# A change to a kernel

A Trainium2 kernel in raw Bass. Each change is traced through the code before it is run; then its result is given, and at the end why.

## The inputs

The reference program's inputs, by name, type and shape:

~~~text
L0_attn_x: float32 [1, 2048, 128]
L0_attn_W_disp: float32 [128, 256]
L0_attn_W_val: float32 [128, 128]
L0_attn_rel_pos_emb: float32 [64, 16]
L0_attn_W_strain: float32 [16, 16]
L0_attn_W_pos: float32 [16, 16]
L0_attn_W_bond: float32 [16, 1]
L0_attn_W_dmg: float32 [16, 16]
L0_attn_b_dmg: float32 [16]
L0_attn_W_dmg_out: float32 [16, 1]
L0_attn_b_dmg_out: float32 [1]
L0_attn_W_cproj: float32 [128, 128]
L0_ffn_m1: float32 [128, 64]
L0_ffn_m2: float32 [64, 8, 64]
L0_ffn_mb: float32 [8, 64]
L0_ffn_w1: float32 [128, 8, 64]
L0_ffn_w2: float32 [64, 8, 128]
L0_ffn_b2: float32 [128]
L1_attn_in_proj_w: float32 [512, 128]
L1_attn_out_proj_w: float32 [128, 256]
L1_attn_conv_w_f: float32 [256, 4]
L1_attn_conv_b_f: float32 [256]
L1_attn_x_proj_w_f: float32 [40, 256]
L1_attn_dt_proj_w_f: float32 [256, 8]
L1_attn_dt_proj_b_f: float32 [256]
L1_attn_A_log_f: float32 [256, 16]
L1_attn_D_f: float32 [256]
L1_attn_conv_w_r: float32 [256, 4]
L1_attn_conv_b_r: float32 [256]
L1_attn_x_proj_w_r: float32 [40, 256]
L1_attn_dt_proj_w_r: float32 [256, 8]
L1_attn_dt_proj_b_r: float32 [256]
L1_attn_A_log_r: float32 [256, 16]
L1_attn_D_r: float32 [256]
L1_ffn_Wg: float32 [128, 128]
L1_ffn_bg: float32 [128]
L1_ffn_We: float32 [8, 128, 128]
L1_ffn_be: float32 [8, 128]
L2_attn_in_proj_w: float32 [384, 128]
L2_attn_in_proj_b: float32 [384]
L2_attn_out_proj_w: float32 [128, 128]
L2_attn_out_proj_b: float32 [128]
L2_attn_Qp_w: float32 [64, 128]
L2_attn_Qp_b: float32 [64]
L2_attn_Kp_w: float32 [64, 128]
L2_attn_Kp_b: float32 [64]
L2_attn_Vp_w: float32 [128, 128]
L2_attn_Vp_b: float32 [128]
L2_attn_lam: float32 []
L2_attn_ff1_w: float32 [512, 128]
L2_attn_ff1_b: float32 [512]
L2_attn_ff2_w: float32 [128, 512]
L2_attn_ff2_b: float32 [128]
L2_attn_ln1_g: float32 [128]
L2_attn_ln1_b: float32 [128]
L2_attn_ln2_g: float32 [128]
L2_attn_ln2_b: float32 [128]
L2_ffn_w1_w: float32 [512, 128]
L2_ffn_w1_s: float32 [512]
L2_ffn_w2_w: float32 [512, 128]
L2_ffn_w2_s: float32 [512]
L2_ffn_h1_w: float32 [512, 512]
L2_ffn_h1_s: float32 [512]
L2_ffn_h2_w: float32 [512, 512]
L2_ffn_h2_s: float32 [512]
L2_ffn_w3_w: float32 [128, 512]
L2_ffn_w3_s: float32 [128]
L3_attn_w_qkv: float32 [384, 128]
L3_attn_w_o: float32 [128, 128]
L3_ffn_w_gate: int32 [384, 128]
L3_ffn_w_up: int32 [384, 128]
L3_ffn_w_down: int32 [128, 384]
~~~

## The kernel

This version passes the check below. Parts that the changes do not touch are left out, as marked.

~~~python
from contextlib import ExitStack
import concourse.bass as bass
from concourse import mybir
P = 128
T = 2048
TB = T // P
C = 128
CH = 512
NCH = T // CH
F32 = mybir.dt.float32
BF16 = mybir.dt.bfloat16
I32 = mybir.dt.int32
ALU = mybir.AluOpType
ACT = mybir.ActivationFunctionType
AX = mybir.AxisListType.X
# ... lines 16 to 18 left out
        self.eng, self.sem, self.n, self.base = eng, sem, 0, 0
# ... lines 20 to 32 left out
    def sb(self, name, shape, dt=F32):
        return self.ctx.enter_context(self.nc.sbuf_tensor(f"{self.tag}_{name}", shape, dt))
    def sem(self, name):
        return self.ctx.enter_context(self.nc.semaphore(f"{self.tag}_{name}"))
# ... lines 37 to 40 left out
    g.X = r.sb("x", [P, TB, C])
    g.hT = r.sb("hT", [C, T])
    g.ident = r.sb("ident", [P, P])
    g.ones = r.sb("ones", [P, P])
    g.eps = r.sb("eps", [P, 1])
    g.ps = ctx.enter_context(nc.psum_tensor("ps", [P, 8 * CH], F32))
# ... lines 47 to 62 left out
def layernorm_transpose(nc, g, tag, load=None, src=None, affine=None, natural=None, transposed=True):
    src = g.X if src is None else src
    with ExitStack() as ctx:
# ... lines 66 to 73 left out
        steps, var_ready, std_ready = r.sem("steps"), r.sem("var_ready"), r.sem("std_ready")
# ... lines 75 to 78 left out
        with nc.Block() as block:
# ... lines 80 to 85 left out
            def _(dve):
# ... lines 87 to 90 left out
                for b in range(TB):
                    last = dve.bn_aggr(mv[:, b, :], st[:, b, :])
# ... lines 93 to 103 left out
                for b in range(0, TB, 2):
                    ins = dve.tensor_scalar(xn[:, b, :], src[:, b, :], mv[:, b, 0:1], rs[:, b:b + 1], ALU.subtract, ALU.mult)
# ... lines 106 to 126 left out
            def _(pe):
                for b in range(TB if transposed else 0):
                    pe.wait_ge(norm_ready if b % 2 == 0 or affine is not None else norm_act, b // 2 + 1 if affine is None else TB // 2)
                    last = pe.transpose(g.ps[:, b * P:(b + 1) * P], xn[:, b, :], g.ident[:, :])
                    if b % 4 == 3:
                        last.then_inc(tr_ready, 1)
def bond_attention(nc, g, I):
    NH, HS, BD, W = 16, 8, 16, 64
    HH = P // BD
# ... lines 136 to 146 left out
    with ExitStack() as ctx:
# ... lines 148 to 259 left out
        L = r.sb("logits", [P, 2 * GPP, CH])
        E = r.sb("exps", [P, 4, W, HH])
        mx = r.sb("maxima", [P, 4, HH])
# ... lines 263 to 272 left out
        maxd, expd = r.sem("max_done"), r.sem("exp_done")
# ... lines 274 to 295 left out
        with nc.Block() as block:
# ... lines 297 to 393 left out
            def _(dve):
# ... lines 395 to 414 left out
                def logits(gi):
                    p = gi // GPP
                    if p >= 2 and gi % GPP == 0:
                        dve.wait_ge(filled, use("l", p - 2, LB - 1) + 1)
                    dve.wait_ge(tanh_done, gi + 1)
                    dve.wait_ge(reduced, TPG * (gi + 1))
                    dve.scalar_tensor_tensor(L[:, gi % (2 * GPP), :], th[:, gi % 2, :], -5.0, bank(3), ALU.mult,
                                             ALU.add).then_inc(logit_done, 1)
# ... lines 423 to 483 left out
                for s in range(NT):
# ... lines 485 to 496 left out
                    for c in range(4):
                        d = 16 * dg + 4 * c + n
                        ins = dve.scalar_tensor_tensor(out[:, c, :], src[:, c, :], pos[:, d:d + 1], bank(1), ALU.add, ALU.subtract)
# ... lines 500 to 521 left out
            def _(act):
                def exps(p):
                    act.wait_ge(emptied, use("l", p, LB - 1) + 1)
                    act.activation(E[:, :, :, :], E[:, :, :, :], ACT.Exp).then_inc(expd, 1)
                def a_of_t_sbuf(p):
# ... lines 527 to 530 left out
                    act.activation(atb[:, p % 2, :], A[:, hf, 0, PAD + q * CH:PAD + (q + 1) * CH], ACT.Identity,
                                   bias=nbd[:, :]).then_inc(atb_ready, 1)
# ... lines 533 to 550 left out
            def _(sp):
                sp.wait_ge(band_zeroed, 16 * 8)
                for p in range(NPH):
                    sp.wait_ge(expd, p + 1)
# ... lines 555 to 557 left out
                    for s in range(2):
                        dst = bass.AP(band.tensor, (p % 2 * 4 * P + s * W) * UB * HH + HH,
                                      [[(UB + 1) * HH, W], [P * UB * HH, 4], [1, W * HH]])
                        sp.dma_start(dst, E[s * W:(s + 1) * W, :, :, :].rearrange("p b d h -> p b (d h)")).then_inc(written, 16)
# ... lines 562 to 568 left out
def masked_ffn(nc, g, I):
    D1, D2, DL = 8, 64, 64
    DF = D1 * D2
    KC = DF // P
    with ExitStack() as ctx:
# ... lines 574 to 579 left out
        pri = r.sb("pri", [P, D2])
        lr = r.sb("lr", [DL + 1, T])
        def load(sp, s):
# ... lines 583 to 587 left out
            sp.dma_start(b2[:, :], I["L0_ffn_b2"].rearrange("(a c) -> a c", a=1).broadcast_to([P, C])).then_inc(s, 16)
            return 6
        layernorm_transpose(nc, g, "ln1", load)
        mx = r.sb("mx", [P, 2, D1])
        px = r.sb("px", [P, 2, D1])
        eq = r.sb("eq", [P, 2, DF])
        pr = r.sb("pr", [P, 2, DF])
        mid = r.sb("mid", [P, 2, DF])
        midT = r.sb("midT", [P, 2, DF])
        lr_ps, lr_sb, const, steps = r.sem("lr_in_psum"), r.sem("lr_copied"), r.sem("const_ready"), r.sem("steps")
        lgt, up, hot, tied, act_ready = r.sem("logits_in_psum"), r.sem("mid_in_psum"), r.sem("equal_found"), r.sem("priority_ready"), r.sem("mid_masked")
        tr, mt, yps, xad, eqd = r.sem("mid_transposed"), r.sem("midT_copied"), r.sem("y_in_psum"), r.sem("x_added"), r.sem("logits_read")
        xb = r.sem("x_biased")
        with nc.Block() as block:
            @block.gpsimd
            def _(pool):
                pool.iota(pri[:, :], [[-1, D2]], base=D2, channel_multiplier=0, allow_small_or_imprecise_dtypes=True).then_inc(const, 1)
                pool.tensor_tensor(g.X[:, :, :], g.X[:, :, :], b2[:, :].unsqueeze(1).broadcast_to([P, TB, C]), ALU.add).then_inc(xb, 1)
                pool.wait_ge(const, 2)
                for b in range(TB):
                    pool.wait_ge(hot, b + 1)
                    if b >= 2:
                        pool.wait_ge(act_ready, b - 1)
                    pool.tensor_tensor(pr[:, b % 2, :].rearrange("p (x y) -> p x y", x=D1), eq[:, b % 2, :].rearrange("p (x y) -> p x y", x=D1),
                                       pri[:, :].unsqueeze(1).broadcast_to([P, D1, D2]), ALU.mult).then_inc(tied, 1)
            @block.tensor
            def _(pe):
# ... lines 615 to 618 left out
                pe.wait_ge(const, 2)
                def logits(b):
                    if b >= 2:
                        pe.wait_ge(eqd, b - 1)
                    pe.matmul(g.ps[:, (b % 2) * CH:(b % 2 + 1) * CH], lr[:, b * P:(b + 1) * P], m2[:, :], start=True, stop=True).then_inc(lgt, 1)
                def middle(b):
                    if b >= 2:
                        pe.wait_ge(act_ready, b - 1)
                    pe.matmul(g.ps[:, (2 + b % 2) * CH:(3 + b % 2) * CH], g.hT[:, b * P:(b + 1) * P], w1[:, :], start=True, stop=True).then_inc(up, 1)
# ... lines 628 to 634 left out
                def last(b):
                    pe.wait_ge(mt, b + 1)
                    if b >= 2:
                        pe.wait_ge(xad, b - 1)
# ... lines 639 to 654 left out
            def _(act):
                act.wait_ge(lr_ps, 1)
                act.copy(lr[0:DL, :], g.ps[0:DL, 0:T]).then_inc(lr_sb, 1)
                for b in range(TB):
# ... lines 659 to 661 left out
                    act.copy(midT[:, b % 2, :], g.ps[:, (4 + b % 2) * CH:(5 + b % 2) * CH]).then_inc(mt, 1)
            @block.vector
            def _(dve):
                step = Steps(dve, steps)
                dve.memset(lr[DL:DL + 1, :], 1.0).then_inc(const, 1)
                grp = lambda ap: ap.rearrange("p (x y) -> p x y", x=D1)
                def mask(b):
                    lg = grp(g.ps[:, (b % 2) * CH:(b % 2 + 1) * CH])
                    dve.wait_ge(lgt, b + 1)
                    step(dve.tensor_reduce(mx[:, b % 2, :], lg, AX, ALU.max))
                    if b >= 2:
                        dve.wait_ge(tied, b - 1)
                    ins = dve.tensor_tensor(grp(eq[:, b % 2, :]), lg, mx[:, b % 2, :].unsqueeze(2).broadcast_to([P, D1, D2]), ALU.is_equal)
                    step(ins)
                    dve.nop().then_inc(hot, 1)
                    dve.nop().then_inc(eqd, 1)
# ... lines 678 to 687 left out
                def finish(b):
                    dve.wait_ge(yps, b + 1)
                    dve.tensor_tensor(g.X[:, b, :], g.X[:, b, :], g.ps[:, (6 + b % 2) * CH:(6 + b % 2) * CH + C], ALU.add).then_inc(xad, 1)
# ... lines 691 to 699 left out
def mamba(nc, g, I):
# ... lines 701 to 705 left out
    with ExitStack() as ctx:
# ... lines 707 to 740 left out
        with ExitStack() as ctx1:
# ... lines 742 to 748 left out
            ed, ud, ld_, steps, asteps, dtd = r1.sem("exp_done"), r1.sem("u_done"), r1.sem("ln_done"), r1.sem("steps"), r1.sem("act_steps"), r1.sem("dt_done")
            aready, stored = r1.sem("a_exp"), r1.sem("bc_stored")
            with nc.Block() as block:
# ... lines 752 to 758 left out
                def _(pe):
                    for h in range(HV):
                        for q in range(NCH):
                            mm = pe.matmul(g.ps[:, h * T + q * CH:h * T + (q + 1) * CH], win[:, h * P:(h + 1) * P],
                                           g.hT[:, q * CH:(q + 1) * CH], start=True, stop=True)
                        mm.then_inc(xps, 1)
                    pe.wait_ge(xcp, 2)
                    for i in range(2):
# ... lines 767 to 769 left out
                        for q in range(NCH):
# ... lines 771 to 775 left out
                        for h in range(HV):
                            for q in range(NCH):
# ... lines 778 to 781 left out
                def _(act):
                    act.activation(Al[:, :, :, :], Al[:, :, :, :], ACT.Exp).then_inc(aready, 1)
                    for h in range(HV):
                        act.wait_ge(xps, h + 1)
                        act.copy(xi[:, h, PADT:PADT + T], g.ps[:, h * T:(h + 1) * T]).then_inc(xcp, 1)
                    def copy_rows(i):
# ... lines 788 to 791 left out
                        act.copy(x3[:, :], g.ps[0:NB + R, 0:T]).then_inc(bccp, 1)
# ... lines 793 to 797 left out
                    for i in range(2):
                        for h in range(HV):
# ... lines 800 to 803 left out
                            act.activation(dtx[:, i, h, :], g.ps[:, h * T:(h + 1) * T], ACT.Relu, bias=bdt[:, i, h:h + 1]).then_inc(asteps, 1)
                            act.activation(e[:, h, :], g.ps[:, h * T:(h + 1) * T], ACT.Abs, bias=bdt[:, i, h:h + 1]).then_inc(vcp, 1)
                        for h in range(HV):
                            act.wait_ge(vcp, HV * i + h + 1)
                            act.activation(e[:, h, :], e[:, h, :], ACT.Exp, scale=-1.0).then_inc(ed, 1)
# ... lines 809 to 814 left out
                def _(dve):
                    step = Steps(dve, steps)
# ... lines 817 to 820 left out
                    for n in range(2 * HV):
# ... lines 822 to 825 left out
                        for k in range(1, KW):
                            ins = dve.scalar_tensor_tensor(xc[:, i, h, :], xi[:, h, at[k]:at[k] + T], cw[:, i, h, k:k + 1], xc[:, i, h, :],
                                                           ALU.mult, ALU.add)
                            if k < KW - 1:
                                step(ins)
                        ins.then_inc(convd, 1)
                    for i in range(2):
# ... lines 833 to 835 left out
                        for h in range(HV):
# ... lines 837 to 839 left out
                            step(dve.scalar_tensor_tensor(u[:, h, :], u[:, h, :], 1.0, e[:, h, :], ALU.subtract, ALU.subtract))
                            step(dve.tensor_tensor(dt[:, i, h, :], dt[:, i, h, :], u[:, h, :], ALU.subtract))
# ... lines 842 to 852 left out
        with ExitStack() as ctx2:
# ... lines 854 to 864 left out
            accd, y_read, s1 = r2.sem("accumulated"), r2.sem("y_read"), r2.sem("steps")
# ... lines 866 to 881 left out
            with nc.Block() as block:
                @block.sync
                def _(sp):
                    for k in range(M // HV):
                        gr, i, half, n, h = place(HV * k)
                        at = slice(half * TH, (half + 1) * TH)
                        if k >= NBS:
                            sp.wait_ge(dbd, HV * (k - NBS + 1))
                        sp.dma_start(Bs[:, k % NBS, :], bcd[i, n, at].unsqueeze(0).broadcast_to([P, TH])).then_inc(b_loaded[k % NBS], 16)
                        if k >= NCS:
                            wait_weighed(sp, HV * (k - NCS + 1))
                        sp.dma_start(Cs[:, k % NCS, :], bcd[i, NS + n, at].unsqueeze(0).broadcast_to([P, TH])).then_inc(c_loaded[k % NCS], 16)
# ... lines 894 to 916 left out
                def _(act):
                    for m in range(M):
# ... lines 919 to 923 left out
                        act.activation(hpair(m), dt[:, i, h, half * TH:(half + 1) * TH], ACT.Exp,
                                       scale=Al[:, i, h, n:n + 1]).then_inc(dad, 1)
                @block.tensor
                def _(pe):
                    for m in range(M):
# ... lines 929 to 935 left out
                        for q in range(2):
                            mm = pe.matmul(g.ps[:, (4 + 2 * h + q) * CH:(5 + 2 * h + q) * CH], g.ident[:, :],
# ... lines 938 to 940 left out
                def _(dve):
                    step = Steps(dve, s1)
                    def scan(m):
                        gr, i, half, n, h = place(m)
                        view = slice(None, None, -1) if i else slice(None)
# ... lines 946 to 965 left out
                    def gather(gr):
                        _, i, half, _, _ = place(gr * SPG)
                        at = slice(half * TH, (half + 1) * TH)
# ... lines 969 to 982 left out
                            weigh(m)
                        if m % SPG == HV - 1 and m > SPG:
                            gather(m // SPG - 1)
                    gather(NG - 1)
        with ExitStack() as ctx3:
            r3 = Room(nc, ctx3, "l1o")
            sz = r3.sb("sz", [P, HV, T])
            zps, szd, gd, yps, xad = r3.sem("z_in_psum"), r3.sem("silu_done"), r3.sem("gated"), r3.sem("y_in_psum"), r3.sem("x_added")
            with nc.Block() as block:
                @block.tensor
                def _(pe):
                    for h in range(HV):
                        for q in range(NCH):
                            pe.matmul(g.ps[:, h * T + q * CH:h * T + (q + 1) * CH], win[:, DI + h * P:DI + (h + 1) * P],
                                      g.hT[:, q * CH:(q + 1) * CH], start=True, stop=True).then_inc(zps, 1)
                    for b in range(TB):
                        pe.wait_ge(gd, HV * NCH)
                        pe.wait_ge(szd, HV * NCH)
                        if b >= 2:
                            pe.wait_ge(xad, b - 1)
                        for h in range(HV):
                            mm = pe.matmul(g.ps[:, (b % 2) * CH:(b % 2) * CH + C], U[:, h, b * P:(b + 1) * P], wout[:, h, :],
                                           start=(h == 0), stop=(h == HV - 1))
                        mm.then_inc(yps, 1)
                @block.scalar
                def _(act):
                    for n in range(HV * NCH):
                        act.wait_ge(zps, n + 1)
                        h, q = divmod(n, NCH)
                        act.activation(sz[:, h, q * CH:(q + 1) * CH], g.ps[:, n * CH:(n + 1) * CH], ACT.Silu).then_inc(szd, 1)
                @block.vector
                def _(dve):
                    for n in range(HV * NCH):
                        h, q = divmod(n, NCH)
                        dve.wait_ge(szd, n + 1)
                        dve.tensor_tensor(U[:, h, q * CH:(q + 1) * CH], U[:, h, q * CH:(q + 1) * CH], sz[:, h, q * CH:(q + 1) * CH],
                                          ALU.mult).then_inc(gd, 1)
                    for b in range(TB):
                        dve.wait_ge(yps, b + 1)
# ... lines 1022 to 1129 stand in the diff
G4 = NH // 4
QC = 1024
NQ = T // QC
SEG = TB * 4
NSEG = G4 * NQ
NPT, NST = 8, 3
ACC = NST * QC
HB = TB // 2
def head_prepare(nc, g, ctx, tag, wqkv, bias, q_scale, k_scale, early):
    BOUND = 40.0
    r = Room(nc, ctx, tag)
    hd = Shared()
    Qs = hd.Qs = r.sb("Qs", [KR, NQ, 4, QC], BF16)
    Ks = hd.Ks = r.sb("Ks", [KR, 2, 4, T], BF16)
    Va = hd.Va = r.sb("Va", [P, TB, NH, HS + 1])
    hd.q_in = q_in = [r.sem("q_stacked0"), r.sem("q_stacked1")]
    hd.k_in = k_in = [r.sem("k_stacked0"), r.sem("k_stacked1")]
    hd.QIN, hd.KIN = QIN, KIN = 16 * (9 + 1), 16 * 9
    hd.sums = nc.dram_tensor(f"{tag}_sums", [NH, HS + 1, T], F32, kind="Internal").ap()
    parts = nc.dram_tensor(f"{tag}_parts", [2, 3, P, T], BF16, kind="Internal").ap()
    mparts = nc.dram_tensor(f"{tag}_mparts", [3, NH, T], BF16, kind="Internal").ap()
    def rows_of(sp, i, hg, dst, cols, sem):
        heads = slice(hg * 4 * HS, (hg + 1) * 4 * HS)
        for a in range(3):
            for b in range(3):
                rows = slice((3 * a + b) * HS, (3 * a + b + 1) * HS)
                sp.dma_start(dst[rows], parts[i, (a, b)[i], heads, cols].rearrange("(h e) t -> e h t", e=HS)).then_inc(sem, 16)
    def stack_q(sp, hg, qc, sem, guard=True):
        cols = slice(qc * QC, (qc + 1) * QC)
        rows_of(sp, 0, hg, Qs[:, qc, :, :], cols, sem)
        if guard:
            sp.dma_start(Qs[PR:KR, qc, :, :], mparts[:, hg * 4:hg * 4 + 4, cols]).then_inc(sem, 16)
    def stack_k(sp, hg, slot, sem):
        rows_of(sp, 1, hg, Ks[:, slot, :, :], slice(0, T), sem)
    def stack_next(sp, seg):
        hg, qc = divmod(seg, NQ)
        if hg + 1 < G4:
            stack_q(sp, hg + 1, qc, q_in[qc])
        if qc == NQ - 1 and hg + 2 < G4:
            stack_k(sp, hg + 2, hg % 2, k_in[hg % 2])
# ... lines 1170 to 1176 left out
    with ExitStack() as ctxg:
# ... lines 1178 to 1181 left out
        def split_guard(dve, step, split):
            for p_ in range(3):
                step(dve.tensor_copy(mp[:, p_, :], mT[:, :]))
                if p_ < 2:
                    step(dve.tensor_tensor(mT[:, :], mT[:, :], mp[:, p_, :], ALU.subtract))
            dve.sem_inc(split, 1)
# ... lines 1188 to 1192 left out
        with ExitStack() as ctx1:
            r1 = Room(nc, ctx1, tag + "p")
            f32 = r1.sb("f32", [P, 2, T])
            pt = r1.sb("pt", [P, 2 * NCH, 3, CH], BF16)
# ... lines 1197 to 1201 left out
            qps, qcp, steps, split, stored = r1.sem("qk_in_psum"), r1.sem("qk_copied"), r1.sem("steps"), r1.sem("split"), [r1.sem("parts_stored0"), r1.sem("parts_stored1")]
# ... lines 1203 to 1205 left out
            with nc.Block() as block:
# ... lines 1207 to 1216 left out
                def _(pe):
                    for i in range(2):
                        for q in range(NCH):
                            mm = pe.matmul(g.ps[:, i * T + q * CH:i * T + (q + 1) * CH], wqkv[:, i, :], g.hT[:, q * CH:(q + 1) * CH],
# ... lines 1221 to 1223 left out
                    for i in (1, 2):
# ... lines 1225 to 1227 left out
                        for q in range(NCH):
                            mm = pe.matmul(g.ps[0:NH, T + q * CH:T + (q + 1) * CH], sel[:, :], sq[:, q * CH:(q + 1) * CH], start=True, stop=True)
                        mm.then_inc(nps, 1)
                    for b in range(TB):
                        mm = pe.matmul(g.ps[:, b * P:(b + 1) * P], g.hT[:, b * P:(b + 1) * P], wqkv[:, 2, :], start=True, stop=True)
                    mm.then_inc(vps, 1)
                    pe.wait_ge(und, 2)
                    pe.matmul(g.ps[0:1, T:T + NH], kmax[:, 1:2], g.ident[0:NH, 0:NH], start=True, stop=True).then_inc(ups, 1)
                @block.scalar
                def _(act):
                    for i, s in enumerate((q_scale, k_scale)):
                        act.wait_ge(qps, i + 1)
                        b = 0.0 if bias is None else bias[i]
                        act.activation(f32[:, i, :], g.ps[:, i * T:(i + 1) * T], ACT.Identity, bias=b, scale=s).then_inc(qcp, 1)
                    for n, (i, s) in enumerate(((1, k_scale), (0, q_scale))):
                        if n:
                            act.wait_ge(nps, 1)
                        b = 0.0 if bias is None else bias[i]
                        act.activation(sq[:, :], g.ps[:, i * T:(i + 1) * T], ACT.Square, bias=b, scale=s).then_inc(squared, 1)
                    act.wait_ge(nps, 2)
                    act.activation(mT[:, :], g.ps[0:NH, T:2 * T], ACT.Sqrt, scale=kmax[:, 0:1]).then_inc(und, 1)
                @block.vector
                def _(dve):
                    step = Steps(dve, steps)
                    dve.memset(onesb[:, :], 1.0).then_inc(onesd, 1)
                    step(dve.memset(Va[:, :, :, :], 1.0))
                    for i in range(2):
                        dve.wait_ge(qcp, i + 1)
                        for q in range(NCH):
                            cols = slice(q * CH, (q + 1) * CH)
                            m = i * NCH + q
                            for p_ in range(3):
                                step(dve.tensor_copy(pt[:, m, p_, :], f32[:, i, cols]))
                                if p_ < 2:
                                    step(dve.tensor_tensor(f32[:, i, cols], f32[:, i, cols], pt[:, m, p_, :], ALU.subtract))
                            dve.nop().then_inc(split, 1)
                        if i == 0:
                            dve.wait_ge(nps, 1)
                            dve.tensor_reduce(kmax[:, 0:1], g.ps[0:NH, T:2 * T], AX, ALU.max).then_inc(kmd, 1)
                    dve.wait_ge(und, 1)
                    step(dve.tensor_reduce(kmax[:, 1:2], mT[:, :], AX, ALU.max))
                    step(dve.tensor_scalar(mT[:, :], mT[:, :], -1.0, None, ALU.mult))
                    dve.sem_inc(und, 1)
                    dve.wait_ge(ups, 1)
                    step(dve.tensor_reduce(umax[:, NH:NH + 1], g.ps[0:1, T:T + NH], AX, ALU.max))
# ... lines 1273 to 1277 left out
                    if bias is None:
                        dve.tensor_copy(vdst, vsrc).then_inc(vcp, 1)
                    else:
                        for b in range(TB):
                            ins = dve.tensor_tensor(Va[:, b, :, 0:HS], g.ps[:, b * P:(b + 1) * P].rearrange("p (h e) -> p h e", e=HS),
                                                    bias[2].rearrange("p (h e) -> p h e", e=HS), ALU.add)
                        ins.then_inc(vcp, 1)
                @block.sync
                def _(sp):
                    sp.wait_ge(onesd, 1)
                    sp.dma_start(Ks[PR:KR, :, :, :].rearrange("p s h t -> p (s h) t"),
                                 onesb[:, :].unsqueeze(1).broadcast_to([3, 2 * 4 * NCH, CH])).then_inc(ones_in, 16)
                    for m in range(2 * NCH):
                        i, q = divmod(m, NCH)
# ... lines 1292 to 1294 left out
                    for i in range(2):
                        sp.wait_ge(stored[i], 16 * 3 * NCH)
# ... lines 1297 to 1302 left out
        with ExitStack() as ctx2:
            r2 = Room(nc, ctx2, tag + "m")
            mx = r2.sb("mx", [P, NH, TB])
            sps, mxd, tr, steps, split, mst = r2.sem("scores_in_psum"), r2.sem("max_done"), r2.sem("max_transposed"), r2.sem("steps"), r2.sem("split"), r2.sem("max_stored")
            gstk = r2.sem("group_stacked")
            GROUP = 16 * 9 * (NQ + 1)
            HB = TB // NQ
            with nc.Block() as block:
                @block.tensor
                def _(pe):
                    flag = pe.value_load(over[0:1, 0:1], min_val=0, max_val=1)
                    with pe.If(flag > 0):
                        for h in range(NH):
                            if h % 4 == 0:
                                pe.wait_ge(gstk, GROUP * (h // 4 + 1))
                            for qc in range(NQ):
                                with pe.Fori(0, HB // 2) as j:
                                    for k in range(2):
                                        pe.wait_ge(mxd, j * 2 + (h * TB + qc * HB + k + 1))
                                        for q in range(NCH):
# ... lines 1323 to 1326 left out
                        for b in range(TB):
                            mm = pe.transpose(g.ps[0:NH, b * P:(b + 1) * P], mx[:, :, b], g.ident[:, :])
                        mm.then_inc(tr, 1)
                @block.vector
                def _(dve):
                    flag = dve.value_load(over[0:1, 0:1], min_val=0, max_val=1)
                    with dve.If(flag > 0):
                        dve.sem_inc(mxd, 2)
                        for h in range(NH):
                            with dve.Fori(0, TB // 2) as j:
                                for k in range(2):
                                    dve.wait_ge(sps, j * 2 + (h * TB + k + 1))
                                    dve.tensor_reduce(mx[:, h, bass.ds(j * 2 + k, 1)], g.ps[:, k * T:(k + 1) * T], AX, ALU.max, negate=True).then_inc(mxd, 1)
                        dve.wait_ge(tr, 1)
                        step = Steps(dve, steps)
# ... lines 1342 to 1363 left out
def head_scores(pe, g, hd, pT, sps, expd, n, j):
# ... lines 1365 to 1368 left out
    if turn >= NST:
        pe.wait_ge(expd, turn - NST + 1)
# ... lines 1371 to 1375 left out
        mm = pe.matmul(g.ps[:, slot * QC + c * CH:slot * QC + (c + 1) * CH], hd.Ks[:, hg % 2, j, kt * P:(kt + 1) * P],
                       hd.Qs[:, qc, j, c * CH:(c + 1) * CH], start=True, stop=True)
    mm.then_inc(sps, 1)
def head_values(pe, g, hd, pT, expd, accr, pvd, n, c):
    seg, kt = divmod(n, TB)
    hg = seg // NQ
    if c == 0:
        pe.wait_ge(expd, 4 * n + 4)
# ... lines 1384 to 1386 left out
        mm = pe.matmul(g.ps[32 * j:32 * j + HS + 1, ACC + c * CH:ACC + (c + 1) * CH],
                       hd.Va[:, kt, hg * 4 + j, :], pT[:, (4 * n + j) % NPT, c * CH:(c + 1) * CH],
                       start=(kt == 0), stop=(kt == TB - 1))
# ... lines 1390 to 1399 left out
def head_exps(act, g, pT, sps, expd, pvd, first, last):
    for n in range(first * TB, last * TB):
        for j in range(4):
# ... lines 1403 to 1407 left out
            act.activation(pT[:, turn % NPT, :], g.ps[:, slot * QC:(slot + 1) * QC], ACT.Exp).then_inc(expd, 1)
def head_attention(nc, g, tag, wqkv, bias, q_scale, k_scale, out_scale, OT):
    with ExitStack() as ctx:
# ... lines 1411 to 1416 left out
        sps, expd, accr = r3.sem("scores_in_psum"), r3.sem("exp_done"), [r3.sem("acc_read0"), r3.sem("acc_read1")]
        pvd = [r3.sem("pv_done0"), r3.sem("pv_done1")]
        steps, azero, kept, back = r3.sem("steps"), r3.sem("acc_zeroed"), r3.sem("sums_stored"), [r3.sem("sums_loaded0"), r3.sem("sums_loaded1")]
        with nc.Block() as block:
# ... lines 1421 to 1425 left out
            def _(sp):
                hd.stack_first(sp)
                for seg in range(NSEG):
                    hg, qc = divmod(seg, NQ)
                    sp.wait_ge(expd, (seg + 1) * SEG)
# ... lines 1431 to 1439 left out
                    sp.dma_start(den[rows, qc, :], sums[hg * 4:hg * 4 + 4, HS:HS + 1, cols].broadcast_to([4, HS, QC])).then_inc(back[seg % 2], 16)
# ... lines 1441 to 1462 left out
def find_cut(dve, step, E, kk, R, drain):
# ... lines 1464 to 1467 left out
    for b in range(NB):
        for k in range(2):
            ins = dve.bn_stats(st[:, b, k, :], E[:, b, k * (T // 2):(k + 1) * (T // 2):2])
    step(ins)
    for b in range(NB):
        ins = dve.bn_aggr(mv[:, b, :], st[:, b, :, :].rearrange("p k s -> p (k s)"))
# ... lines 1474 to 1517 left out
def find_rest(dve, step, E, R, found, kept, drain):
# ... lines 1519 to 1522 left out
    for b in range(HB):
# ... lines 1524 to 1528 left out
        if b:
            dve.sem_inc(found, 1)
# ... lines 1531 to 1535 left out
    dve.sem_inc(found, 1)
def keep_by_bisection(dve, step, E, kk, room, kept):
# ... lines 1538 to 1567 left out
    dve.sem_inc(kept, HB)
def dual_attention(nc, g, I):
# ... lines 1570 to 1573 left out
    with ExitStack() as ctx:
# ... lines 1575 to 1579 left out
        with ExitStack() as ctxh:
# ... lines 1581 to 1592 left out
            def load(sp, s):
                sp.dma_start(w[:, :, :].rearrange("c i o -> c (i o)"), I["L2_attn_in_proj_wT"]).then_inc(s, 16)
                sp.dma_start(bqk[:, :], I["L2_attn_in_proj_b"][0:2 * C].rearrange("(i p) -> p i", p=P), allow_slow_non_contiguous=True).then_inc(s, 16)
                sp.dma_start(bv[:, :], I["L2_attn_in_proj_b"][2 * C:3 * C].rearrange("(a c) -> a c", a=1).broadcast_to([P, C])).then_inc(s, 16)
                sp.dma_start(bp[:, 0:1], I["L2_attn_Qp_b"].rearrange("(p a) -> p a", a=1), allow_slow_non_contiguous=True).then_inc(s, 16)
                sp.dma_start(bp[:, 1:2], I["L2_attn_Kp_b"].rearrange("(p a) -> p a", a=1), allow_slow_non_contiguous=True).then_inc(s, 16)
                sp.dma_start(lam[:, 0:1], I["L2_attn_lam"].rearrange("(p a) -> p a", a=1).broadcast_to([P, 1]), allow_slow_non_contiguous=True).then_inc(s, 16)
# ... lines 1600 to 1623 left out
            E = rs.sb("E", [P, HB, T])
            mx = rs.sb("mx", [P, HB])
            ssum = rs.sb("ssum", [P, HB])
            S = Shared()
# ... lines 1628 to 1633 left out
            hps, expd, accr = he.sem("scores_in_psum"), he.sem("exp_done"), [he.sem("acc_read0"), he.sem("acc_read1")]
            pvd, kept_o = [he.sem("pv_done0"), he.sem("pv_done1")], he.sem("sums_stored")
            for half in range(2):
                blocks = range(half * HB, (half + 1) * HB)
                with ExitStack() as ctx2:
# ... lines 1639 to 1645 left out
                    with nc.Block() as block:
# ... lines 1647 to 1680 left out
                        def _(act):
# ... lines 1682 to 1685 left out
                            for b in range(HB):
                                act.wait_ge(mxd, b + 1)
                                side = (b + 1) % 2
                                act.activation(E[:, b, :], g.ps[:, side * T:(side + 1) * T], ACT.Exp, bias=mx[:, b:b + 1],
                                               accum_out=S.Z[:, b:b + 1]).then_inc(exd, 1)
# ... lines 1691 to 1707 left out
                with ExitStack() as ctx3:
# ... lines 1709 to 1716 left out
                    steps, fsteps, gsteps, kept, found = r3.sem("steps"), r3.sem("fast_steps"), r3.sem("general_steps"), r3.sem("rows_kept"), r3.sem("rest_found")
# ... lines 1718 to 1775 left out
                with ExitStack() as ctx4:
# ... lines 1777 to 1785 left out
                    vin, summed, steps, fin = r4.sem("v_loaded"), r4.sem("rows_summed"), r4.sem("steps"), r4.sem("sparse_done")
                    tr, pcp, ops, ocp, otr = r4.sem("p_transposed"), r4.sem("p_copied"), r4.sem("values_done"), r4.sem("values_copied"), r4.sem("values_transposed")
                    oin, divided, yps = r4.sem("sums_loaded"), r4.sem("divided"), r4.sem("y_in_psum")
                    NT = HQ * TB
                    with nc.Block() as block:
# ... lines 1791 to 1855 left out
                        def _(dve):
# ... lines 1857 to 1861 left out
                            def share(q):
# ... lines 1863 to 1868 left out
                                for j in range(4):
                                    b = half * HB + 4 * q + j
                                    ins = dve.scalar_tensor_tensor(dense[:, b, :], g.ps[:, (6 + q) * CH + j * P:(6 + q) * CH + (j + 1) * P],
# ... lines 1872 to 1875 left out
                            if half:
                                for q in range(NCH):
                                    dve.wait_ge(yps, q + 1)
                                    part = dense[:, 4 * q:4 * q + 4, :]
# ... lines 1880 to 1889 left out
        with ExitStack() as ctx4:
# ... lines 1891 to 1893 left out
            add, fps, rel, yps, yd = r4.sem("src_added"), r4.sem("ff_in_psum"), r4.sem("relu_done"), r4.sem("y_in_psum"), r4.sem("y_done")
# ... lines 1895 to 1932 left out
def ternary_ffn(nc, g, I):
    H = 512
    K = H // P
    with ExitStack() as ctx:
# ... lines 1937 to 1959 left out
        zps, gel = r.sem("hidden_in_psum"), r.sem("gelu_done")
        yps, ysc, xad = r.sem("y_in_psum"), r.sem("y_scaled"), r.sem("x_added")
        N1 = K * NCH
        with nc.Block() as block:
# ... lines 1964 to 1999 left out
            def _(act):
# ... lines 2001 to 2005 left out
                for i in range(2 * N1):
# ... lines 2007 to 2011 left out
                    act.activation(dst[:, m, q * CH:(q + 1) * CH], g.ps[:, (4 + i % 4) * CH:(5 + i % 4) * CH], ACT.Gelu,
                                   scale=sc[:, 2 + layer, m:m + 1]).then_inc(gel, 1)
# ... lines 2014 to 2027 left out
def int8_ffn(nc, g, I):
# ... lines 2029 to 2032 left out
    with ExitStack() as ctx:
# ... lines 2034 to 2048 left out
        yps, xad = r.sem("y_in_psum"), r.sem("x_added")
# ... lines 2050 to 2093 left out
def plain_attention(nc, g, I):
    S = T
# ... lines 2096 to 2107 left out
        yps, xad = r.sem("y_in_psum"), r.sem("x_added")
# ... lines 2109 to 2135 left out
def build_program(nc, I, out, layers=LAYERS):
# ... lines 2137 to 2168 left out
    I = {k[3:]: nc.dram_tensor(k, a.shape, mybir.dt.from_np(a.dtype), kind="ExternalInput").ap() for k, a in arrays.items()}
# ... lines 2170 to 2173 left out
~~~

## The check

Each version is built for the chip and then run in the instruction-level simulator with its race detector on. The run must end, and the outputs must be finite and agree with the reference within bounds. A version can fail by a data race, a semaphore race, a deadlock, NaN or inf, wrong values, a read of memory that it has not written, or a refusal by the build. The simulator fills memory that was never written with NaN and refuses most reads of bytes that still belong to an earlier tile.

## Change 1, to the kernel above

~~~diff
--- before.py
+++ after.py
@@ -1022,108 +1022,176 @@
                         dve.tensor_tensor(g.X[:, b, :], g.X[:, b, :], g.ps[:, (b % 2) * CH:(b % 2) * CH + C], ALU.add).then_inc(xad, 1)
 def gated_experts(nc, g, I):
     E = 8
+    ROUND = 12582912.0
     with ExitStack() as ctx:
         r = Room(nc, ctx, "l1f")
         wg = r.sb("wg", [C, C])
-        bg = r.sb("bg", [P, C])
+        bg = r.sb("bg", [1, C])
         we = r.sb("we", [C, E, C])
         be = r.sb("be", [E, C])
         pri = r.sb("pri", [P, C])
         def load(sp, s):
             sp.dma_start(wg[:, :], I["L1_ffn_Wg"]).then_inc(s, 16)
-            sp.dma_start(bg[:, :], I["L1_ffn_bg"].rearrange("(a c) -> a c", a=1).broadcast_to([P, C])).then_inc(s, 16)
+            sp.dma_start(bg[:, :], I["L1_ffn_bg"].rearrange("(a c) -> a c", a=1)).then_inc(s, 16)
             sp.dma_start(we[:, :, :], I["L1_ffn_We"].rearrange("e d f -> d e f")).then_inc(s, 16)
             sp.dma_start(be[:, :], I["L1_ffn_be"]).then_inc(s, 16)
             return 4
         layernorm_transpose(nc, g, "ln3", load)
-        lg = r.sb("lg", [P, TB, C])
-        ex = r.sb("ex", [P, TB, C])
-        eq = r.sb("eq", [P, TB, C])
+        ex = r.sb("ex", [P, 2, 4, C])
+        eq = r.sb("eq", [P, 4, C])
         mx = r.sb("mx", [P, TB])
+        nmx = r.sb("minus_mx", [P, TB])
+        se = r.sb("sum_of_exps", [P, TB])
         pr = r.sb("prob", [P, TB])
-        px = r.sb("px", [P, TB])
+        px = r.sb("px", [P, 4])
+        fl = r.sb("whole_eighths", [P, 4])
         oh = r.sb("oh", [P, TB, E])
-        ohT = r.sb("ohT", [E, TB, P])
-        acc = r.sb("acc", [P, 2, C])
+        ohT = r.sb("ohT", [E, 2, CH])
+        acc = r.sb("acc", [P, 2, 4, C])
+        o = r.sb("o", [P, 2, C])
         z = r.sb("z", [P, 2, E, C])
         y = r.sb("y", [P, 2, C])
-        const, steps, lps, sub, expd, hot = r.sem("const_ready"), r.sem("steps"), r.sem("logits_in_psum"), r.sem("max_subtracted"), r.sem("exp_done"), r.sem("expert_known")
-        otr, ocp, zps, zrd, bps, bcp = r.sem("onehot_transposed"), r.sem("onehot_copied"), r.sem("z_in_psum"), r.sem("z_read"), r.sem("bias_in_psum"), r.sem("bias_copied")
+        const, steps, lps, expd, hot = r.sem("const_ready"), r.sem("steps"), r.sem("logits_in_psum"), r.sem("exp_done"), r.sem("expert_known")
+        otr, ocp, zps, bps, bcp = r.sem("onehot_transposed"), r.sem("onehot_copied"), r.sem("z_in_psum"), r.sem("bias_in_psum"), r.sem("bias_copied")
+        zrd = [r.sem("z_masked_by_vector"), r.sem("z_masked_by_scalar")]
         xad, yd, probd, psteps = r.sem("x_added"), r.sem("chosen_done"), r.sem("prob_ready"), r.sem("pool_steps")
+        def logits_at(b):
+            q = b // 4
+            return g.ps[:, (q % 2) * CH + (b % 4) * C:(q % 2) * CH + (b % 4 + 1) * C]
+        def z_at(b):
+            return 4 * CH + (b % 2) * 2 * CH
         with nc.Block() as block:
             @block.gpsimd
             def _(pool):
                 psteps_ = Steps(pool, psteps)
                 pool.iota(pri[:, :], [[-1, C]], base=C, channel_multiplier=0, allow_small_or_imprecise_dtypes=True).then_inc(const, 1)
-                pool.wait_ge(probd, 1)
                 for b in range(TB):
                     pool.wait_ge(yd, b + 1)
-                    pool.wait_ge(bcp, b + 1)
-                    psteps_(pool.tensor_tensor(acc[:, b % 2, :], acc[:, b % 2, :], y[:, b % 2, :], ALU.add))
-                    psteps_(pool.tensor_scalar(acc[:, b % 2, :], acc[:, b % 2, :], 0.0, pr[:, b:b + 1], ALU.max, ALU.mult))
-                    pool.tensor_tensor(g.X[:, b, :], g.X[:, b, :], acc[:, b % 2, :], ALU.add).then_inc(xad, 1)
+                    pool.wait_ge(bcp, b // 4 + 1)
+                    pool.wait_ge(probd, b // 4 + 1)
+                    psteps_(pool.tensor_tensor(o[:, b % 2, :], acc[:, b // 4 % 2, b % 4, :], y[:, b % 2, :], ALU.add))
+                    psteps_(pool.tensor_scalar(o[:, b % 2, :], o[:, b % 2, :], 0.0, pr[:, b:b + 1], ALU.max, ALU.mult))
+                    pool.tensor_tensor(g.X[:, b, :], g.X[:, b, :], o[:, b % 2, :], ALU.add).then_inc(xad, 1)
             @block.tensor
             def _(pe):
-                for b in range(TB):
-                    mm = pe.matmul(g.ps[:, b * P:(b + 1) * P], g.hT[:, b * P:(b + 1) * P], wg[:, :], start=True, stop=True)
-                    if b % 4 == 3:
-                        mm.then_inc(lps, 1)
-                pe.wait_ge(hot, 1)
-                for b in range(TB):
-                    mm = pe.transpose(g.ps[0:E, T + b * P:T + (b + 1) * P], oh[:, b, :], g.ident[:, :])
-                mm.then_inc(otr, 1)
-                pe.wait_ge(ocp, 1)
-                for b in range(TB):
-                    o = (b % 2) * 2 * CH
+                def logits(q):
+                    if q >= 2:
+                        pe.wait_ge(hot, q - 1)
+                        pe.wait_ge(expd, 4 * (q - 1))
+                    for b in range(4 * q, 4 * q + 4):
+                        pe.matmul(logits_at(b), g.hT[:, b * P:(b + 1) * P], wg[:, :], start=True, stop=False)
+                        mm = pe.matmul(logits_at(b), g.ones[0:1, :], bg[:, :], start=False, stop=True)
+                    mm.then_inc(lps, 1)
+                def experts(b):
                     if b >= 2:
-                        pe.wait_ge(zrd, b - 1)
-                        pe.wait_ge(bcp, b - 1)
-                    pe.matmul(g.ps[:, (4 + b % 2) * CH:(4 + b % 2) * CH + C], ohT[:, b, :], be[:, :], start=True, stop=True).then_inc(bps, 1)
+                        pe.wait_ge(zrd[b % 2], b // 2)
                     for k in range(2):
-                        mm = pe.matmul(g.ps[:, o + k * CH:o + (k + 1) * CH], g.hT[:, b * P:(b + 1) * P],
+                        mm = pe.matmul(g.ps[:, z_at(b) + k * CH:z_at(b) + (k + 1) * CH], g.hT[:, b * P:(b + 1) * P],
                                        we[:, 4 * k:4 * k + 4, :].rearrange("d e f -> d (e f)"), start=True, stop=True)
                     mm.then_inc(zps, 1)
+                def bias(q):
+                    pe.wait_ge(hot, q + 1)
+                    if q:
+                        pe.wait_ge(ocp, q)
+                    for b in range(4):
+                        mm = pe.transpose(g.ps[0:E, 2 * CH + b * P:2 * CH + (b + 1) * P], oh[:, 4 * q + b, :], g.ident[:, :])
+                    mm.then_inc(otr, 1)
+                    pe.wait_ge(ocp, q + 1)
+                    if q:
+                        pe.wait_ge(bcp, q)
+                    for b in range(4):
+                        mm = pe.matmul(g.ps[:, 3 * CH + b * C:3 * CH + (b + 1) * C], ohT[:, q % 2, b * P:(b + 1) * P], be[:, :],
+                                       start=True, stop=True)
+                    mm.then_inc(bps, 1)
+                logits(0)
+                logits(1)
+                experts(0)
+                experts(1)
+                for q in range(NCH):
+                    bias(q)
+                    if q + 2 < NCH:
+                        logits(q + 2)
+                    for b in range(4 * q + 2, min(4 * q + 6, TB)):
+                        experts(b)
             @block.scalar
             def _(act):
-                act.wait_ge(sub, 1)
-                act.activation(ex[:, :, :], lg[:, :, :], ACT.Exp).then_inc(expd, 1)
-                act.wait_ge(otr, 1)
-                act.copy(ohT[:, :, :].rearrange("e b t -> e (b t)"), g.ps[0:E, T:2 * T]).then_inc(ocp, 1)
-                for b in range(TB):
-                    act.wait_ge(bps, b + 1)
+                def exps(q):
+                    act.wait_ge(hot, q + 1)
+                    if q >= 2:
+                        act.wait_ge(expd, 4 * (q - 1))
+                    for b in range(4 * q, 4 * q + 4):
+                        act.activation(ex[:, q % 2, b % 4, :], logits_at(b), ACT.Exp, bias=nmx[:, b:b + 1], accum_out=se[:, b:b + 1]).then_inc(expd, 1)
+                def bias_copies(q):
+                    act.wait_ge(otr, q + 1)
+                    if q >= 2:
+                        act.wait_ge(bps, q - 1)
+                    act.copy(ohT[:, q % 2, :], g.ps[0:E, 2 * CH:3 * CH]).then_inc(ocp, 1)
+                    act.wait_ge(bps, q + 1)
+                    if q >= 2:
+                        act.wait_ge(xad, 4 * (q - 1))
+                    act.copy(acc[:, q % 2, :, :].rearrange("p b c -> p (b c)"), g.ps[:, 3 * CH:4 * CH]).then_inc(bcp, 1)
+                def mask(b):
+                    act.wait_ge(zps, b + 1)
+                    act.wait_ge(hot, b // 4 + 1)
                     if b >= 2:
-                        act.wait_ge(xad, b - 1)
-                    act.copy(acc[:, b % 2, :], g.ps[:, (4 + b % 2) * CH:(4 + b % 2) * CH + C]).then_inc(bcp, 1)
+                        act.wait_ge(yd, b - 1)
+                    for e in range(E):
+                        ins = act.activation(z[:, 1, e, :], g.ps[:, z_at(b) + e * C:z_at(b) + (e + 1) * C], ACT.Copy, scale=oh[:, b, e:e + 1])
+                    ins.then_inc(zrd[1], 1)
+                exps(0)
+                for q in range(NCH):
+                    bias_copies(q)
+                    if q + 1 < NCH:
+                        exps(q + 1)
+                    mask(4 * q + 1)
+                    mask(4 * q + 3)
             @block.vector
             def _(dve):
                 step = Steps(dve, steps)
-                for q in range(NCH):
+                def gate(q):
+                    part = slice(4 * q, 4 * q + 4)
                     dve.wait_ge(lps, q + 1)
-                    last = dve.tensor_tensor(lg[:, 4 * q:4 * q + 4, :], g.ps[:, q * CH:(q + 1) * CH].rearrange("p (b c) -> p b c", c=C),
-                                             bg[:, :].unsqueeze(1).broadcast_to([P, 4, C]), ALU.add)
-                step(last)
-                bc = lambda v: v.unsqueeze(2).broadcast_to([P, TB, C])
-                step(dve.tensor_reduce(mx[:, :], lg[:, :, :], AX, ALU.max))
-                step(dve.tensor_tensor(eq[:, :, :], lg[:, :, :], bc(mx[:, :]), ALU.is_equal))
-                dve.tensor_tensor(lg[:, :, :], lg[:, :, :], bc(mx[:, :]), ALU.subtract).then_inc(sub, 1)
-                dve.wait_ge(const, 1)
-                step(dve.tensor_tensor(eq[:, :, :], eq[:, :, :], pri[:, :].unsqueeze(1).broadcast_to([P, TB, C]), ALU.mult))
-                step(dve.tensor_reduce(px[:, :], eq[:, :, :], AX, ALU.max))
-                step(dve.tensor_tensor(eq[:, :, :], eq[:, :, :], bc(px[:, :]), ALU.is_equal))
-                dve.tensor_reduce(oh[:, :, :], eq[:, :, :].rearrange("p b (a e) -> p b e a", e=E), AX, ALU.add).then_inc(hot, 1)
-                dve.wait_ge(expd, 1)
-                step(dve.tensor_reduce(pr[:, :], ex[:, :, :], AX, ALU.add))
-                step(dve.reciprocal(pr[:, :], pr[:, :]))
-                dve.sem_inc(probd, 1)
-                for b in range(TB):
-                    o = (b % 2) * 2 * CH
-                    dve.wait_ge(zps, b + 1)
-                    dve.tensor_tensor(z[:, b % 2, :, :], g.ps[:, o:o + 2 * CH].rearrange("p (e f) -> p e f", e=E),
-                                      oh[:, b, :].unsqueeze(2).broadcast_to([P, E, C]), ALU.mult).then_inc(zrd, 1)
-                    dve.wait_ge(zrd, b + 1)
+                    step(dve.tensor_reduce(mx[:, part], g.ps[:, (q % 2) * CH:(q % 2 + 1) * CH].rearrange("p (b c) -> p b c", c=C), AX, ALU.max))
+                    dve.tensor_scalar(nmx[:, part], mx[:, part], -1.0, None, ALU.mult)
+                    if q == 0:
+                        dve.wait_ge(const, 1)
+                    for b in range(4):
+                        last = dve.scalar_tensor_tensor(eq[:, b, :], logits_at(4 * q + b), mx[:, 4 * q + b:4 * q + b + 1], pri[:, :],
+                                                        ALU.is_equal, ALU.mult)
+                    step(last)
+                    step(dve.tensor_reduce(px[:, :], eq[:, :, :], AX, ALU.max))
+                    step(dve.tensor_scalar(fl[:, :], px[:, :], -0.125, C / 8 - 0.4375, ALU.mult, ALU.add))
+                    step(dve.tensor_scalar(fl[:, :], fl[:, :], ROUND, None, ALU.add))
+                    step(dve.tensor_scalar(fl[:, :], fl[:, :], ROUND, None, ALU.subtract))
+                    step(dve.scalar_tensor_tensor(px[:, :], fl[:, :], 8.0, px[:, :], ALU.mult, ALU.add))
+                    dve.tensor_tensor(oh[:, part, :], pri[:, 0:E].unsqueeze(1).broadcast_to([P, 4, E]), px[:, :].unsqueeze(2).broadcast_to([P, 4, E]),
+                                      ALU.is_equal).then_inc(hot, 1)
+                    dve.wait_ge(hot, q + 1)
+                def probability(q):
+                    part = slice(4 * q, 4 * q + 4)
+                    dve.wait_ge(expd, 4 * q + 4)
+                    dve.reciprocal(pr[:, part], se[:, part]).then_inc(probd, 1)
+                def choose(b):
+                    k = b % 2
+                    if k == 0:
+                        dve.wait_ge(zps, b + 1)
+                        dve.tensor_tensor(z[:, 0, :, :], g.ps[:, z_at(b):z_at(b) + 2 * CH].rearrange("p (e f) -> p e f", e=E),
+                                          oh[:, b, :].unsqueeze(2).broadcast_to([P, E, C]), ALU.mult).then_inc(zrd[0], 1)
+                    dve.wait_ge(zrd[k], b // 2 + 1)
+                    step(dve.tensor_tensor(z[:, k, 0:4, :], z[:, k, 0:4, :], z[:, k, 4:8, :], ALU.add))
+                    step(dve.tensor_tensor(z[:, k, 0:2, :], z[:, k, 0:2, :], z[:, k, 2:4, :], ALU.add))
                     if b >= 2:
                         dve.wait_ge(xad, b - 1)
-                    dve.tensor_reduce(y[:, b % 2, :], z[:, b % 2, :, :].rearrange("p e f -> p f e"), AX, ALU.add).then_inc(yd, 1)
+                    dve.tensor_tensor(y[:, k, :], z[:, k, 0, :], z[:, k, 1, :], ALU.add).then_inc(yd, 1)
+                    dve.wait_ge(yd, b + 1)
+                gate(0)
+                for q in range(NCH):
+                    if q + 1 < NCH:
+                        gate(q + 1)
+                    for b in range(4 * q, 4 * q + 4):
+                        choose(b)
+                        if b == 4 * q:
+                            probability(q)
 NH, HS = 16, 8
 PR = 9 * HS
 KR = PR + 3
~~~

### Trace

1. The hunks, in order.
- `ROUND = 12582912.0` is added.
- `bg` shrinks from `[P, C]` to `[1, C]`, and its DMA loses the broadcast; `load` still issues four DMAs and returns 4.
- `lg` goes. `ex`, `eq`, `acc`, `px` and `ohT` become per-group buffers. `nmx`, `se`, `fl` and `o` are new.
- Semaphore `sub` goes, `zrd` becomes two semaphores, and `probd` and `bcp` count groups of four blocks.
- PSUM: logits use banks 0/1, transposes bank 2, bias bank 3, z banks 4-5 (even b) and 6-7 (odd b).
- Pool writes `o` instead of updating `acc` in place.
- PE is split into `logits`, `experts` and `bias`, interleaved.
- ACT gets `exps`, `bias_copies` and `mask`; DVE gets `gate`, `probability` and `choose`.

2. Arithmetic of the one-hot. `pri[c] = 128 - c`. The fused `is_equal, mult` followed by max gives px = 128 - idx, with idx the first maximum. fl = -0.125*px + 15.5625 = idx/8 - 0.4375. With idx = 8a + e this is a + e/8 - 0.4375, so its offset from a lies between -0.4375 and 0.4375. ROUND is 1.5 * 2^23, where the fp32 spacing is 1. The add is stored as fp32 before the subtract, so fl = a. Then px = 8a + 128 - 8a - e = 128 - e, which equals `pri[e]`. The old `"p b (a e) -> p b e a"` sum also chose e = idx mod 8. Values agree, including idx = 0 (-0.4375 rounds to 0) and idx = 127 (15.4375 rounds to 15).

3. Bias and probability. The two matmuls `start=True, stop=False` and `start=False, stop=True` run back to back on the same 128 columns. Does the next block's start spoil a closed block in the same bank? The Trainium skill's PSUM page says the first matmul of a group clears bits over the bank and not data, and each block is closed before the next opens, so all four sums survive. `g.ones[0:1, :]` is `[1,128]` against `bg` `[1,128]`, both from partition 0. Where `g.ones` is filled is left out; the name and its allocation beside `ident` are all that is printed. The probability is 1/sum(exp(l - max)), as before, now through `bias=nmx` and `accum_out=se`.

4. DVE `gate` hazards. `mx` is stepped before `nmx` and the fused ops read it. `nmx` has no step of its own, but a stepped instruction follows it on the strict-FIFO engine, and ACT waits for the later `hot`. `eq` is read by a stepped reduce before the next gate overwrites it. `px` is read by the unstepped `oh` op, and `dve.wait_ge(hot, q + 1)` closes that. The first fused op waits for `const`. Each fused op has one tensor in PSUM and the other in SBUF, which is legal.

5. Banks 0/1. `logits(2)` waits for hot >= 1 and expd >= 4, so gate(0) and the four exps of group 0 have finished with bank 0. `logits(3)` waits for hot >= 2 and expd >= 8. Can ACT and DVE read one bank together? `exps(q)` waits for hot q+1, so gate(q) is past bank q%2, and gate(q+1) reads the other bank. gate(q+2) needs `lps`, which comes after expd. No collision.

6. Banks 2/3. Transposes of q wait for ocp >= q, the copy of q-1 out of bank 2. Bias matmuls wait for ocp >= q+1 (ohT filled) and bcp >= q (bank 3 read). ACT's overwrite of `ohT[:, q % 2]` waits for bps >= q-1, the matmuls of q-2. Its write to `acc[:, q % 2]` waits for xad >= 4(q-1): at q=2 that is 4, blocks 0 to 3 all consumed; at q=3 it is 8.

7. z banks. `experts(b)` waits for `zrd[b % 2]` >= b//2. For b=2: 1, DVE's read of block 0. For b=3: 1, ACT's last of the eight copies of block 1. For b=15: 7, the mask of 13. ACT touches only banks 6-7 and DVE only 4-5. `z[:, 1]` is rewritten by mask(b) after yd >= b-1, that is choose(b-2). `z[:, 0]` is rewritten after `dve.wait_ge(yd, b + 1)` at the end of the previous choose. DVE's in-place adds for odd b follow zrd[1] >= b//2+1, and each add is stepped.

8. Is `ACT.Copy` with `scale=oh[:, b, e:e + 1]` legal? The ScalarE page allows per-partition pointer scales and says they work the same whichever table is read; the Copy id gets its own operand handling in the back end, and the Trainium skill does not say that this excludes a pointer scale. The bias is left at its default. The multiplication by 0 or 1 is exact on finite data, so the three-level add picks the expert's row. A small refusal risk stays.

9. Pool. `y[:, k]` is rewritten after xad >= b-1. For `o[:, b % 2]`, does anything order the write at b behind the read at b-2? Pool waits for yd >= b+1, and choose(b) raised it only after waiting for xad >= b-1, the final add of block b-2. Closed. `pr` is read after probd >= b//4+1, and `acc` after bcp >= b//4+1.

10. Deadlock, first trip. PE: logits 0 and 1, experts 0 and 1, then bias(0) waits for hot 1. DVE gates 0 and 1. ACT does exps(0) and copies ohT (ocp 1), PE issues bps 1, ACT copies acc (bcp 1). PE logits(2) has hot 1 and expd 4. experts(2) needs choose(0), available. experts(3) needs mask(1): ACT passes exps(1) on hot 2, and block 1's z is present. DVE probability(0) has expd 4 and choose(1) has mask(1). choose(2) waits for xad 1: pool has yd 1, bcp 1, probd 1. mask(3) waits for zps 4 and yd 2. experts(4) needs choose(2), experts(5) needs mask(3): both free.

11. Middle and last trips. gate(2) needs lps 3, issued before experts(2). bias(1) needs ocp 2, which ACT reaches after mask(3). experts(7) needs mask(5), behind exps(2), behind gate(2). bias_copies(2) waits for xad 4, behind choose(3), which only needs mask(3). gate(3) needs lps 4, issued before experts(6). At q=3 PE issues bias(3), then experts 14 and 15; mask(13) and choose(12) need zps 14 and 13, issued in trip q=2. No cycle appears.

12. Semaphores and space. Each of hot, expd, zrd[0], zrd[1], yd, xad, ocp and bcp is raised by one engine in order. The three 8 KiB buffers `lg`, `ex`, `eq` become 4 + 2 KiB, so space falls.

13. No ordering, value or deadlock fault follows from the printed lines. The riskiest new access is ACT's masked write of `z[:, 1]`, closed by `act.wait_ge(yd, b - 1)` together with `zrd[1]`. What remains open is the pointer scale on Copy and the unseen fill of `g.ones`. The forecast is a pass.

Verdict before the run: it passes the check (chance of passing: 88 in 100).

### Result

The version passed the check. It also gave the right result on a Trainium2 chip.

## Why change 1 passed

A near version failed with a data race:

~~~text
PsumBankConflict: PSUM bank conflict (core 0): Activation READ(ps) and the earlier DVE READ(ps) both use PSUM bank 0, partitions 0-31, and nothing orders them: the earlier instruction is DVE instruction #1407 and engine Activation is only synchronized with DVE instructions through #1403.
[cut]
~~~

From that version to this one:

~~~diff
--- before.py
+++ after.py
@@ -1038,5 +1038,5 @@
             return 4
         layernorm_transpose(nc, g, "ln3", load)
-        ex = r.sb("ex", [P, C])
+        ex = r.sb("ex", [P, 2, 4, C])
         eq = r.sb("eq", [P, 4, C])
         mx = r.sb("mx", [P, TB])
@@ -1052,5 +1052,5 @@
         z = r.sb("z", [P, 2, E, C])
         y = r.sb("y", [P, 2, C])
-        const, steps, lps, sub, expd, hot = r.sem("const_ready"), r.sem("steps"), r.sem("logits_in_psum"), r.sem("max_negated"), r.sem("exp_done"), r.sem("expert_known")
+        const, steps, lps, expd, hot = r.sem("const_ready"), r.sem("steps"), r.sem("logits_in_psum"), r.sem("exp_done"), r.sem("expert_known")
         otr, ocp, zps, bps, bcp = r.sem("onehot_transposed"), r.sem("onehot_copied"), r.sem("z_in_psum"), r.sem("bias_in_psum"), r.sem("bias_copied")
         zrd = [r.sem("z_masked_by_vector"), r.sem("z_masked_by_scalar")]
@@ -1117,7 +1117,9 @@
             def _(act):
                 def exps(q):
-                    act.wait_ge(sub, q + 1)
+                    act.wait_ge(hot, q + 1)
+                    if q >= 2:
+                        act.wait_ge(expd, 4 * (q - 1))
                     for b in range(4 * q, 4 * q + 4):
-                        act.activation(ex[:, :], logits_at(b), ACT.Exp, bias=nmx[:, b:b + 1], accum_out=se[:, b:b + 1]).then_inc(expd, 1)
+                        act.activation(ex[:, q % 2, b % 4, :], logits_at(b), ACT.Exp, bias=nmx[:, b:b + 1], accum_out=se[:, b:b + 1]).then_inc(expd, 1)
                 def bias_copies(q):
                     act.wait_ge(otr, q + 1)
@@ -1151,5 +1153,5 @@
                     dve.wait_ge(lps, q + 1)
                     step(dve.tensor_reduce(mx[:, part], g.ps[:, (q % 2) * CH:(q % 2 + 1) * CH].rearrange("p (b c) -> p b c", c=C), AX, ALU.max))
-                    dve.tensor_scalar(nmx[:, part], mx[:, part], -1.0, None, ALU.mult).then_inc(sub, 1)
+                    dve.tensor_scalar(nmx[:, part], mx[:, part], -1.0, None, ALU.mult)
                     if q == 0:
                         dve.wait_ge(const, 1)
@@ -1187,7 +1189,8 @@
                     if q + 1 < NCH:
                         gate(q + 1)
-                    probability(q)
                     for b in range(4 * q, 4 * q + 4):
                         choose(b)
+                        if b == 4 * q:
+                            probability(q)
 NH, HS = 16, 8
 PR = 9 * HS
~~~

The easiest place to break is banks 0/1, where the new code lets both DVE and ACT read the logits straight from `g.ps`. In `gate(q)`, DVE's `tensor_reduce` reads the whole of bank q % 2 and the four `scalar_tensor_tensor` ops read `logits_at(...)` in it, and ACT's `exps(q)` reads the same bank. What keeps them apart is `act.wait_ge(hot, q + 1)`. `hot` is raised by the `oh` op, which follows `step(last)` after the fused reads. The next gate reads the other bank, and `gate(q + 2)` needs an `lps` that PE raises only after `pe.wait_ge(expd, 4 * (q - 1))` in `logits`.

The near version waited for `sub`, raised by the `nmx` op before the fused reads. Its message fits. ACT was synchronized with DVE only through #1403, likely that `nmx` op. The earlier DVE read #1407 of bank 0 is likely one of the fused `is_equal, mult` ops. The message gives the rule that two engines' reads of one bank need an order. The Trainium skill's PSUM page agrees: colliding ScalarE and VectorE reads raise `PSUM_COLLISION`, reads against reads included.

The same diff also double-buffers `ex`, adds an `expd` wait and moves `probability(q)`. The message shows nothing about those.

The trace in hindsight. The forecast was right. Step 5 decided it: it asked "Can ACT and DVE read one bank together?" and closed it with the wait on hot q+1, which is what the near version lacked. Step 13 ranked the masked write of `z[:, 1]` as riskiest.

False: step 11, "choose(3), which only needs mask(3)". It also waits for xad 2 through `dve.wait_ge(xad, b - 1)`. Pool can supply that after choose(1), so the conclusion stands.

Step 3 rested on the left-out fill of `g.ones`, and step 8 on a guess about `ACT.Copy` with a pointer scale. The passing run, right on the chip too, settles both. No step examined the rewrite of `ex[:, q % 2, ...]`, which `act.wait_ge(expd, 4 * (q - 1))` covers.

To carry over. When a change makes a second engine read a PSUM bank directly, check that its wait follows the first engine's last read of that bank, and not merely the op that produces the operand it needs.
